# A change to a kernel

A Trainium2 kernel in raw Bass. Each change is traced through the code before it is run; then its result is given, and at the end why.

## The inputs

From the reference program:

~~~python
kernel_name = 'mk_conv_attn_hybrid_d2_conv_nchw128_1d9f73'
~~~

The reference program's inputs, by name, type and shape:

~~~text
x: float32 [4, 128, 64, 64]
L0_conv_pe: float32 [4096, 128]
L0_conv_norm_g: float32 [128]
L0_conv_norm_b: float32 [128]
L0_conv_conv1_w: float32 [128, 1, 3, 3]
L0_conv_conv1_b: float32 [128]
L0_conv_ca1_w: float32 [32, 128]
L0_conv_ca2_w: float32 [128, 32]
L0_conv_conv2_w: float32 [128, 1, 3, 3]
L0_conv_conv2_b: float32 [128]
L0_conv_head_w: float32 [1, 128]
L0_conv_head_b: float32 [1]
L0_conv_in_proj_w: float32 [512, 128]
L0_conv_conv1d_w: float32 [256, 4]
L0_conv_conv1d_b: float32 [256]
L0_conv_x_proj_w: float32 [40, 256]
L0_conv_dt_proj_w: float32 [256, 8]
L0_conv_dt_proj_b: float32 [256]
L0_conv_A_log: float32 [256, 16]
L0_conv_D: float32 [256]
L0_conv_out_proj_w: float32 [128, 256]
L1_attn_W_qkv: float32 [128, 384]
L1_attn_W_out: float32 [128, 128]
L1_attn_b_out: float32 [128]
L1_ffn_router_w: float32 [128, 8]
L1_ffn_router_b: float32 [8]
L1_ffn_expert_w: float32 [8, 128, 128]
L1_ffn_expert_b: float32 [8, 128]
~~~

## The kernel

This version passes the check below. Parts that the changes do not touch are left out, as marked.

~~~python
import numpy as np
import concourse.bass as bass
from concourse import mybir
from contextlib import ExitStack
F32, BF16, F16, I32 = mybir.dt.float32, mybir.dt.bfloat16, mybir.dt.float16, mybir.dt.int32
ALU, ACT, AX = mybir.AluOpType, mybir.ActivationFunctionType, mybir.AxisListType
B, C, H, W = 4, 128, 64, 64
L = H * W
PS = 4
NP_ = (H // PS) * (W // PS)
TT = NP_ // 128
OFF = PS * PS
NT = TT * OFF
DI, DS, DR, DC = 2 * C, 16, C // 16, 4
HD = DI // 128
CH = 512
NCH = L // CH
# ... lines 18 to 24 left out
class Chain:
    def __init__(self, eng, sem):
        self.eng, self.sem, self.n = eng, sem, 0
    def __call__(self, ins):
        self.n += 1
        ins.then_inc(self.sem, 1)
        self.eng.wait_ge(self.sem, self.n)
class Kernel:
# ... lines 33 to 38 stand in the diff
        self.group = sb("group", [128, 32, 4])
        self.wz = sb("wz", [128, DI])
        self.wx = sb("wx", [128, DI])
        self.taps = sb("taps", [128, HD, DC])
        self.xpw = sb("xpw", [128, HD, 128])
        self.dtw = sb("dtw", [128, DI])
        self.sel = sb("sel", [128, 32, 128], BF16)
        self.pick = sb("pick", [128, 2, HEADS, 128], F16)
        self.outw = sb("outw", [128, HD, C])
        self.wqkv = sb("wqkv", [128, 3 * C])
        self.wout = sb("wout", [128, C])
        self.expw = sb("expw", [128, NE, C])
        self.expb = sb("expb", [128, 4, C])
        self.routw = sb("routw", [128, NE])
        self.iota = sb("iota", [128, NP_], BF16)
        self.lower = sb("lower", [128, TT, NP_], BF16)
        self.rowmask = sb("rowmask", [128, NCH, 32], BF16)
        self.hwin = sb("hwin", [128, 33])
# ... lines 57 to 63 stand in the diff
        self.amat = sb("amat", [128, HD, DS])
        self.rtb = sb("rtb", [128, NE])
        self.rank8 = sb("rank8", [128, NE])
        self.perm = sb("perm", [128, TT, NP_])
        self.permt = sb("permt", [128, TT, NP_])
        self.hlast = sb("hlast", [128, DS, HD, 1])
        self.small = sb("small", [128, 160])
        self.flag = sb("flag", [1, 1], I32)
        self.R = sb("arena", [128, ARENA])
        self.ps = ctx.enter_context(nc.psum_tensor("ps", [128, 8 * CH], F32))
    def sem(self, name):
# ... lines 75 to 88 stand in the diff
    return v[:, y]
def patch_tiles(tiles, t, y):
    n = PS * 128
    at = (t * PS + y) * n
    return tiles[:, at:at + n].rearrange("p (x h w) -> p x h w", x=PS, w=W // PS)
def setup(k):
    nc, w = k.nc, k.ins
    loaded, zeroed, built = k.sem("weights_loaded"), k.sem("zeroed"), k.sem("masks_built")
# ... lines 97 to 103 stand in the diff
    pieces.append((k.cols[:, C_HB:C_HB + 1], w["L0_conv_head_b"].partition_broadcast(128)))
    pieces.append((k.convw[:, 0, :], w["L0_conv_conv1_w"].rearrange("c a y x -> c (a y x)")))
    pieces.append((k.convw[:, 1, :], w["L0_conv_conv2_w"].rearrange("c a y x -> c (a y x)")))
    pieces.append((k.wx[:, :], w["in_projT"][:, 0:DI]))
    pieces.append((k.wz[:, :], w["in_projT"][:, DI:2 * DI]))
    pieces.append((k.taps[:, :, :], w["L0_conv_conv1d_w"].rearrange("(h p) k -> p h k", h=HD)))
    pieces.append((k.outw[:, :, :], w["out_projT"].rearrange("(h p) c -> p h c", h=HD)))
    pieces.append((k.wqkv[:, :], w["L1_attn_W_qkv"]))
    pieces.append((k.wout[:, :], w["L1_attn_W_out"]))
    pieces.append((k.routw[:, :], w["L1_ffn_router_w"]))
    pieces.append((k.rtb[:, :], w["L1_ffn_router_b"].partition_broadcast(128)))
    pieces.append((k.expw[:, :, :], w["L1_ffn_expert_w"].rearrange("e d c -> d e c")))
# ... lines 116 to 123 stand in the diff
            late.append((k.xpw[:, h, 32 * g:32 * g + 32], w["x_projT"][h * 128:(h + 1) * 128, DR:DR + 2 * DS]))
    for h in range(HD):
        late.append((k.xpw[:, h, 96:96 + DR], w["x_projT"][h * 128:(h + 1) * 128, 0:DR]))
    late.append((k.dtw[96:96 + DR, :], w["dt_projT"]))
    for q in range(4):
        late.append((k.expb[32 * q:32 * q + NE, q, :], w["L1_ffn_expert_b"]))
    total = 16 * (len(pieces) + len(late))
# ... lines 131 to 136 stand in the diff
            for dst, src in late:
                sp.dma_start(dst, src, allow_slow_non_contiguous=True).then_inc(loaded, 16)
        @block.gpsimd
        def _(pool):
            step = Chain(pool, built)
            step(pool.memset(k.ident[:, :], 0.0))
            step(pool.affine_select(out=k.ident[:, :], in_=k.ident[:, :], compare_op=ALU.not_equal, fill=1.0,
# ... lines 144 to 166 left out
            step(pool.affine_select(out=v, in_=v, compare_op=ALU.not_equal, fill=1.0,
                                    base=0, pattern=[[-32, NCH // 2], [-1, 2], [0, 32]], channel_multiplier=1))
            step(pool.memset(k.owin[:, :], 0.0))
            step(pool.memset(k.owin[:, 1:2], 1.0))
            step(pool.memset(k.ones[:, :], 1.0))
            step(pool.memset(k.cols[:, C_ONE:C_ONE + 1], 1.0))
        @block.vector
        def _(dve):
            for t in (k.hwin[:, :], k.xpw[:, :, :], k.dtw[:, :], k.expb[:, :, :], k.small[:, :]):
                dve.memset(t, 0.0).then_inc(zeroed, 1)
        @block.scalar
        def _(act):
            step = Chain(act, k.sem("a_made"))
# ... lines 180 to 187 stand in the diff
    pad = [k.at(o, PW * PW).rearrange("p (h w) -> p h w", w=PW) for o in (PAD1_AT, PAD2_AT)]
    inner = [p[:, 1:H + 1, 1:W + 1] for p in pad]
    feat, sq, xp = k.at(FEAT_AT, L), k.at(SQ_AT, L), k.at(XP_AT, L)
    NG, PT, RG = 4, 4, H // 4
    S = k.small
    stats = S[:, 0:48].rearrange("p (n s) -> p n s", s=6)
    mv, g2, gm, rstd, t0, t1 = S[:, 48:50], S[:, 50:52], S[:, 52:53], S[:, 53:54], S[:, 54:55], S[:, 55:56]
    csum, ctot, hid, ca = S[:, 56:56 + NG], S[:, 64:65], S[0:C // 4, 65:66], S[:, 66:67]
    colv, rank = S[:, 68:70], S[:, 70:72]
    diag = k.at(DIAG_AT, 2 * PT * 128).rearrange("p (i t n) -> p i t n", i=2, t=PT)
    work = k.at(X1_AT, 4096)
# ... lines 199 to 205 stand in the diff
    csm, hmm, hre, amm, ca_s, sums, sq_s = (k.sem(n) for n in ("csum_ready", "hid_mm", "hid_relu", "att_mm", "att_ready", "channel_sums", "squares"))
    head, sigs, pv, bd_s, bc, pm, pt = (k.sem(n) for n in ("head_mm", "sigmoids", "pv_ready", "scores_spread", "scores_bcast", "perm_ready", "permt_mm"))
    vch, diag_s = k.sem("v_chain"), k.sem("diag_ready")
    def tap(i, g, j):
        return pad[i][:, RG * g + j // 3:RG * g + j // 3 + RG, j % 3:j % 3 + W]
    def pair(i, g):
        return (NG * i + g) % 3
    def group(t, g):
        return t[:, g * RG * W:(g + 1) * RG * W].rearrange("p (h w) -> p h w", w=W)
# ... lines 215 to 222 stand in the diff
                for y in range(PS):
                    for h in range(8):
                        sp.dma_start(dst[16 * h:16 * h + 16, t, y, :], pe_v[t, y, h]).then_inc(pe_in, 16)
            sp.wait_ge(pe_in, 16 * TT * PS * 8)
        @block.gpsimd
        def _(pool):
            for p in pad:
                pool.memset(p[:, 0:PW:PW - 1, :], 0.0).then_inc(border, 1)
                pool.memset(p[:, 1:H + 1, 0:PW:PW - 1], 0.0).then_inc(border, 1)
            pool.wait_ge(xn, 1)
            for t in range(TT):
                for y in range(PS):
                    pool.tensor_scalar(patch_tiles(xp, t, y), patch_order(x, t, y), gm, rstd, ALU.subtract, ALU.mult)\
                        .then_inc(k.sem("patches_ready"), 1)
        @block.vector
        def _(dve):
            step = Chain(dve, vch)
            for n in range(2):
# ... lines 241 to 248 stand in the diff
            dve.scalar_tensor_tensor(g2[:, 1:2], mv[:, 0:1], mv[:, 0:1], mv[:, 1:2], ALU.mult, ALU.add).then_inc(gn_in, 1)
            dve.wait_ge(gn_sum, 1)
            step(dve.tensor_copy(gm, k.bank(0, 1)))
            step(dve.tensor_tensor(t0, gm, gm, ALU.mult))
# ... lines 253 to 256 left out
            step(dve.tensor_tensor(t1, rstd, rstd, ALU.mult))
            step(dve.tensor_tensor(t1, t1, t0, ALU.mult))
            step(dve.tensor_scalar(t1, t1, -0.5, 1.5, ALU.mult, ALU.add))
            step(dve.tensor_tensor(rstd, rstd, t1, ALU.mult))
            dve.wait_ge(border, 4)
            dve.tensor_scalar(inner[0], x.rearrange("p (h w) -> p h w", w=W), gm, rstd, ALU.subtract, ALU.mult).then_inc(xn, 1)
            def taps(i, g):
                dve.wait_ge(conv, NG * i + g + 1)
                for j in range(PT, 9):
                    if j > PT:
                        dve.wait_ge(taps_s, (NG * i + g) * (9 - PT) + (j - PT))
                    ins = dve.scalar_tensor_tensor(group(feat, g), tap(i, g, j), k.convw[:, i, j:j + 1],
                                                   group(k.ps, pair(i, g)) if j == PT else group(feat, g), ALU.mult, ALU.add)
# ... lines 270 to 275 stand in the diff
            dve.tensor_tensor(rows[1], k.bank(7), rows[1], ALU.add).then_inc(pv, 1)
            taps(1, 0)
            dve.wait_ge(gelu[0], NG)
            step(dve.reduce_sum(ctot, csum, axis=AX.X))
# ... lines 280 to 282 left out
            dve.tensor_scalar(hid, k.bank(6, 1)[0:C // 4, :], 0.0, None, ALU.max).then_inc(hre, 1)
# ... lines 284 to 291 left out
            dve.scalar_tensor_tensor(bd, rows[0][:, 0:32].unsqueeze(1).broadcast_to([128, NCH, 32]), 1.0 / OFF,
# ... lines 293 to 295 left out
            for t in range(TT):
                step(dve.scalar_tensor_tensor(junk[:, 0:128], smb[:, 128 * t:128 * t + 128], 1.0, k.ident[:, :],
# ... lines 298 to 305 left out
        def _(act):
            act.wait_ge(gn_var, 1)
            act.activation(rstd, t0, ACT.Sqrt).then_inc(gn_std, 1)
            act.wait_ge(xn, 1)
            act.activation(sq.rearrange("p (h w) -> p h w", w=W), inner[0], ACT.Square).then_inc(sq_s, 1)
            act.wait_ge(border, 4)
            for g in range(NG):
                act.wait_ge(taps_s, (g + 1) * (9 - PT))
                act.activation(pad[1][:, 1 + RG * g:1 + RG * g + RG, 1:W + 1], group(feat, g), ACT.Gelu,
                               bias=k.cols[:, C_B1:C_B1 + 1], accum_out=csum[:, g:g + 1]).then_inc(gelu[0], 1)
            act.wait_ge(amm, 1)
            act.activation(ca, k.bank(7, 1), ACT.Sigmoid).then_inc(ca_s, 1)
            act.wait_ge(ca_s, 1)
            for g in range(NG):
# ... lines 320 to 325 stand in the diff
        @block.tensor
        def _(pe):
            pe.wait_ge(gn_in, 1)
# ... lines 329 to 342 left out
            def over_channels(bank, window, rhs):
                for a in range(2):
                    for b in range(NCH // 2):
# ... lines 346 to 357 left out
            pe.matmul(k.bank(6, 1)[0:C // 4, :], k.ca1[:, :], ctot, start=True, stop=True).then_inc(hmm, 1)
# ... lines 359 to 365 left out
            pe.matmul(k.bank(3, NP_), k.ones[:, :], bd.rearrange("p n q -> p (n q)"), start=True, stop=True).then_inc(bc, 1)
            for t in range(TT):
                pe.wait_ge(pm, t + 1)
                for u in range(TT):
                    last = pe.transpose(k.bank(4, 128, NP_ * u + 128 * t), k.perm[:, t, 128 * u:128 * u + 128], k.ident[:, :])
            last.then_inc(pt, 1)
    k.clear()
def sort_tokens(k):
    nc = k.nc
    xp, xt, pe_t = k.at(XP_AT, L), k.at(XT_AT, L), k.at(PE_AT, L)
    x1 = k.at(X1_AT, L)
    x1v = x1.rearrange("p (s o) -> p o s", o=OFF)
    tr, xtr, std, nrm, pmm, vch = (k.sem(n) for n in ("tr_done", "var_ready", "std_ready", "norm_done", "perm_mm", "v_chain"))
    st = k.at(FEAT_AT, NT * 6).rearrange("p (n s) -> p n s", s=6)
    mv = k.at(FEAT_AT + 192, NT * 2).rearrange("p (n s) -> p n s", s=2)
    rs = k.at(FEAT_AT + 256, NT)
    with nc.Block() as block:
        @block.tensor
        def _(pe):
            for i in range(NT):
                last = pe.transpose(k.ps[:, i * 128:(i + 1) * 128], xp[:, i * 128:(i + 1) * 128], k.ident[:, :])
                if i % 4 == 3:
                    last.then_inc(tr, 1)
            for o in range(0, OFF, 2):
                pe.wait_ge(nrm, NT)
                for oo in (o, o + 1):
                    for t in range(TT):
                        last = pe.matmul(k.bank(o // 2, NP_, (oo % 2) * NP_), xt[:, (t * OFF + oo) * 128:(t * OFF + oo + 1) * 128],
                                         k.perm[:, t, :], start=t == 0, stop=t == TT - 1)
                last.then_inc(pmm, 1)
        @block.vector
        def _(dve):
            step = Chain(dve, vch)
            for g in range(NT // 4):
                dve.wait_ge(tr, g + 1)
                step(dve.tensor_tensor(xt[:, g * CH:(g + 1) * CH], k.bank(g), pe_t[:, g * CH:(g + 1) * CH], ALU.add))
                for i in range(4 * g, 4 * g + 4):
                    dve.bn_stats(st[:, i, :], xt[:, i * 128:(i + 1) * 128]).then_inc(vch, 1)
                    step.n += 1
            dve.wait_ge(vch, step.n)
            for i in range(NT):
                dve.bn_aggr(mv[:, i, :], st[:, i, :]).then_inc(vch, 1)
                step.n += 1
            dve.wait_ge(vch, step.n)
            dve.tensor_scalar(rs, mv[:, :, 1], 1e-5, None, ALU.add).then_inc(xtr, 1)
            dve.wait_ge(std, 1)
            step(dve.reciprocal(rs, rs))
            for i in range(NT):
                dve.tensor_scalar(xt[:, i * 128:(i + 1) * 128], xt[:, i * 128:(i + 1) * 128], mv[:, i, 0:1], rs[:, i:i + 1],
                                  ALU.subtract, ALU.mult).then_inc(nrm, 1)
        @block.scalar
        def _(act):
            act.wait_ge(xtr, 1)
            act.activation(rs, rs, ACT.Sqrt).then_inc(std, 1)
            for g in range(OFF // 2):
                act.wait_ge(pmm, g + 1)
                act.activation(x1v[:, 2 * g:2 * g + 2, :], k.bank(g).rearrange("p (o s) -> p o s", o=2), ACT.Identity,
                               bias=k.cols[:, C_NB:C_NB + 1], scale=k.cols[:, C_G:C_G + 1]).then_inc(k.sem("x1_ready"), 1)
    k.clear()
XC_AT, SZ_AT, DBC_AT, XI_AT = 0, 8192, 16384, 20480
def project(k):
    nc = k.nc
    x1 = k.at(X1_AT, L)
# ... lines 429 to 434 left out
    with nc.Block() as block:
        @block.tensor
        def _(pe):
            def xproj(c):
                pe.wait_ge(xc_s, c * HD + HD)
                pe.wait_ge(xp_ev, c + 1)
                for h in range(HD):
                    last = pe.matmul(k.bank(4), k.xpw[:, h, :], xc[:, h, cols_of(c)], start=h == 0, stop=h == HD - 1)
                last.then_inc(xp_mm, 1)
            def inproj(c):
                for h in range(HD):
                    pe.wait_ge(xi_ev, c * HD + (h + 1))
                    pe.matmul(k.bank(h), k.wx[:, h * 128:(h + 1) * 128], x1[:, cols_of(c)], start=True, stop=True).then_inc(xi_mm, 1)
                for h in range(HD):
                    pe.wait_ge(z_ev, c * HD + (h + 1))
                    pe.matmul(k.bank(2 + h), k.wz[:, h * 128:(h + 1) * 128], x1[:, cols_of(c)], start=True, stop=True).then_inc(z_mm, 1)
            inproj(0)
            with pe.Fori(1, NCH) as c:
                inproj(c)
                xproj(c - 1)
            xproj(NCH - 1)
        @block.scalar
        def _(act):
            def keep_xi(c):
                for h in range(HD):
                    act.wait_ge(xi_mm, c * HD + (h + 1))
                    act.activation(xi[:, h, cols_of(c, CH, DC - 1)], k.bank(h), ACT.Copy).then_inc(xi_ev, 1)
            def silu_x(c):
                for h in range(HD):
                    act.wait_ge(tap_s, c * (HD * DC) + (HD * (DC - 1) + h + 1))
                    act.activation(xc[:, h, cols_of(c)], xc[:, h, cols_of(c)], ACT.Silu,
                                   bias=k.cols[:, C_CB + h:C_CB + h + 1]).then_inc(xc_s, 1)
            def silu_z(c):
                for h in range(HD):
                    act.wait_ge(z_mm, c * HD + (h + 1))
                    act.activation(sz[:, h, cols_of(c)], k.bank(2 + h), ACT.Silu).then_inc(z_ev, 1)
            def keep_dbc(c):
                act.wait_ge(xp_mm, c + 1)
                act.activation(dbc[:, cols_of(c)], k.bank(4), ACT.Copy).then_inc(xp_ev, 1)
            for s, n in ((xi_ev, HD), (z_ev, HD), (xp_ev, 1)):
                act.sem_inc(s, n)
            keep_xi(0)
            silu_z(0)
            with act.Fori(1, NCH) as c:
# ... lines 479 to 482 left out
            silu_x(NCH - 1)
            keep_dbc(NCH - 1)
        @block.vector
        def _(dve):
            dve.memset(xi[:, :, 0:DC - 1], 0.0).then_inc(k.sem("xi_pad"), 1)
            dve.wait_ge(k.sem("xi_pad"), 1)
            with dve.Fori(0, NCH) as c:
                dve.wait_ge(xi_ev, c * HD + (2 * HD))
                for t in range(DC):
                    for h in range(HD):
                        src, w, out = xi[:, h, cols_of(c, CH, t)], k.taps[:, h, t:t + 1], xc[:, h, cols_of(c)]
                        if t == 0:
                            dve.tensor_scalar(out, src, w, None, ALU.mult).then_inc(tap_s, 1)
                        else:
                            dve.wait_ge(tap_s, c * (HD * DC) + (HD * (t - 1) + h + 1))
                            dve.scalar_tensor_tensor(out, src, w, out, ALU.mult, ALU.add).then_inc(tap_s, 1)
    k.clear()
def cols_of(c, n=CH, at=0):
    return slice(c * n + at, (c + 1) * n + at) if isinstance(c, int) else bass.ds(c * n + at, n)
def scan(k):
# ... lines 503 to 506 left out
    at = [DBC_AT + L]
    def ring(n, cols=HD * CH):
        out = [k.at(at[0] + i * cols, cols) for i in range(n)]
        at[0] += n * cols
# ... lines 511 to 516 left out
    pieces = [t.bitcast(BF16) for t in ring(2, CH // 2)]
# ... lines 518 to 535 left out
    def chunks(prepare, body, eng):
# ... lines 537 to 539 left out
        with eng.Fori(1, NCH // 2 - 1) as cc:
            for q in range(2):
                body(cc * 2 + q, q, True)
        body(NCH - 2, 0, True)
        body(NCH - 1, 1, False)
    def first(c):
        return isinstance(c, int) and c == 0
    with nc.Block() as block:
        @block.tensor
        def _(pe):
            def prepare(c, q):
                if not first(c):
                    pe.wait_ge(rx_s, c * 2)
                for h in range(HD):
                    last = pe.matmul(k.bank(h), k.dtw[:, h * 128:(h + 1) * 128], dbc[:, cols_of(c)], start=True, stop=True)
                last.then_inc(dt_mm, 1)
            def total(c, s):
# ... lines 557 to 559 left out
                for h in range(HD):
                    last = pe.matmul(k.bank(6 + h), k.ident[:, :], halves(g[s % 4])[:, h, :], start=s == 0, stop=s == DS - 1)
                last.then_inc(y_mm, 1)
            def body(c, q, more):
                pe.wait_ge(pc_s, c * 1 + 1)
                for s in range(DS):
                    n = c * DS + s
                    pe.wait_ge(dbx_s, n + 1)
                    pe.matmul(k.bank(2 + s % 2), k.sel[:, s, :], pieces[q], start=True, stop=True).then_inc(b_mm, 1)
                    kind = pooled((s - 2) % DS)
                    pe.wait_ge(cs_s if kind else hv_s, count(kind, c, s - 2))
                    pe.matmul(k.bank(4 + s % 2), k.sel[:, DS + s, :], pieces[q], start=True, stop=True).then_inc(c_mm, 1)
# ... lines 572 to 578 left out
            for s in range(DS - 4, DS):
                total(NCH - 1, s)
        @block.scalar
        def _(act):
            def abs_exp(c):
                act.wait_ge(dt_mm, c * 1 + 1)
                for h in range(HD):
                    act.activation(halves(ab)[:, h, :], k.bank(h), ACT.Abs, bias=k.cols[:, C_DTB + h:C_DTB + h + 1]).then_inc(ab_s, 1)
                for h in range(HD):
                    act.activation(halves(rx)[:, h, :], k.bank(h), ACT.Relu, bias=k.cols[:, C_DTB + h:C_DTB + h + 1]).then_inc(rx_s, 1)
# ... lines 589 to 593 left out
            def high(c, q):
                act.activation(pieces[q][0:96, :], dbc[0:96, cols_of(c)], ACT.Copy).then_inc(hi_s, 1)
            def middle(c, q):
                act.wait_ge(r_s, c * 1 + 1)
                act.activation(pieces[q][0:64, :], rest[0:64, :], ACT.Copy).then_inc(mid_s, 1)
# ... lines 599 to 619 left out
        def _(pool):
            def wait(sem, value):
                pool.wait_ge(sem, value)
                pool.sem_inc(k.sem("pool_waits_met"), 1)
            def remainder(c, q):
                wait(hi_s, c * 1 + 1)
                pool.tensor_tensor(rest[0:64, :], dbc[0:64, cols_of(c)], pieces[q][0:64, :], ALU.subtract).then_inc(r_s, 1)
            def low(c, q):
                wait(mid_s, c * 1 + 1)
                pool.tensor_tensor(pieces[q][0:32, :], rest[0:32, :], pieces[q][0:32, :], ALU.subtract).then_inc(pc_s, 1)
            def softplus(c, q, part):
# ... lines 631 to 637 left out
                if part == 2:
                    wait(dt_s, c * 2 + 1)
                    pool.tensor_tensor(halves(u[q]), halves(dt[q]), xc[:, :, cols_of(c)], ALU.mult).then_inc(dt_s, 1)
# ... lines 641 to 655 left out
            def prepare(c, q):
# ... lines 657 to 661 left out
                pool.sem_inc(hl_s, DS)
                pool.sem_inc(hp_s, NP)
# ... lines 664 to 669 left out
        def _(dve):
# ... lines 671 to 718 left out
            dve.sem_inc(dbx_s, 2)
            dve.sem_inc(hv_s, NV)
            dve.sem_inc(cs_s, NP)
            dve.sem_inc(sc_s, 8)
            dve.sem_inc(fin_s, 1)
            dve.sem_inc(y_mm, 4)
# ... lines 725 to 727 left out
T_AT = 20480
def unsort(k, b):
    nc = k.nc
    y = k.at(SZ_AT, HD * L).rearrange("p (h n) -> p h n", h=HD)
    om, x, xp, t1 = k.at(DBC_AT, L), k.at(0, L), k.at(4096, L), k.at(T_AT, L)
    x_in, xp_s, o_mm, o_ev, t_mm = (k.sem(n) for n in ("x_in", "patches_ready", "outproj_mm", "outproj_read", "unsort_mm"))
    t_ev = k.sem("tokens_ready")
    with nc.Block() as block:
        @block.sync
        def _(sp):
            for i in range(4):
                sp.dma_start(x[:, i * 1024:(i + 1) * 1024], k.ins["x"][b, :, i * 1024:(i + 1) * 1024]).then_inc(x_in, 16)
        @block.gpsimd
        def _(pool):
            pool.wait_ge(x_in, 64)
            for t in range(TT):
                for r in range(PS):
                    pool.tensor_copy(patch_tiles(xp, t, r), patch_order(x, t, r)).then_inc(xp_s, 1)
        @block.tensor
        def _(pe):
            for i in range(NT):
                u, o = i // OFF, i % OFF
                for h in range(HD):
                    first = u * 128 * OFF + o
                    last = pe.matmul(k.ps[:, i * 128:(i + 1) * 128], y[:, h, first:first + 127 * OFF + 1:OFF], k.outw[:, h, :],
                                     start=h == 0, stop=h == HD - 1)
                if i % 4 == 3:
                    last.then_inc(o_mm, 1)
            pe.wait_ge(o_ev, NT // 4)
            for g in range(NT // 4):
                t, o4 = g // 4, g % 4
                for u in range(TT):
                    pe.matmul(k.bank(g), k.permt[:, u, t * 128:(t + 1) * 128], om[:, u * OFF * 128 + o4 * CH:u * OFF * 128 + (o4 + 1) * CH],
                              start=u == 0, stop=False)
                pe.wait_ge(xp_s, g + 1)
                for j in range(4):
                    last = pe.matmul(k.bank(g, 128, 128 * j), xp[:, g * CH + 128 * j:g * CH + 128 * j + 128], k.ident[:, :],
                                     start=False, stop=j == 3)
                last.then_inc(t_mm, 1)
        @block.scalar
        def _(act):
            for g in range(0, NT // 4):
                act.wait_ge(o_mm, g + 1)
                act.activation(om[:, g * CH:(g + 1) * CH], k.bank(g), ACT.Copy).then_inc(o_ev, 1)
        @block.vector
        def _(dve):
            for g in range(NT // 4):
                dve.wait_ge(t_mm, g + 1)
                dve.tensor_copy(t1[:, g * CH:(g + 1) * CH], k.bank(g)).then_inc(t_ev, 1)
                dve.wait_ge(t_ev, g + 1)
                tile_stats(k, dve, g, TN_AT, T_AT)
# ... lines 779 to 784 left out
def normalize(k, dve, act, tn_at, x_at, eps):
    x, tn = k.at(x_at, L), k.at(tn_at, L)
    S = k.small
# ... lines 788 to 805 left out
TN_AT, TNT_AT = 24576, 28672
QF_AT, KF_AT, KH_AT, KL_AT, QH_AT, QL_AT = 0, 4096, 8192, 10240, 40960, 24576
QS_AT, KS_AT, V_AT, SUM_AT, RL_AT = 0, 32768, 16384, 26624, 43008
S_MV, S_SSQ, S_MAX, S_SC, S_U, S_PART = 0, 100, 102, 104, 106, 112
def stack_heads(k, sp, to, high_at, low_at, high_groups, a, b, done):
    hi, lo = (k.at(at, L // 2).bitcast(F16) for at in (high_at, low_at))
    stack = k.at(to, 2 * L).bitcast(F16).rearrange("p (h n) -> p h n", h=HEADS)
    for g in range(4):
        src = hi if g in high_groups else lo
        for h in range(HEADS):
            sp.dma_start(stack[32 * g:32 * g + 32, h, a:b], src[32 * h:32 * h + 32, a:b]).then_inc(done, 16)
def qkv(k):
    nc = k.nc
    K_, Q_ = 0, 1
    tn, tnt = k.at(TN_AT, L), k.at(TNT_AT, L)
# ... lines 821 to 827 left out
    S = k.small
    ssq, mx, sc, u = (S[:, a:a + n] for a, n in ((S_SSQ, 2), (S_MAX, 2), (S_SC, 2), (S_U, 1)))
    part = S[:, S_PART:S_PART + 4 * NCH].rearrange("p (w m c) -> p w m c", w=2, m=2)
# ... lines 831 to 834 left out
    with nc.Block() as block:
        @block.tensor
        def _(pe):
            for i in range(NT):
                pe.wait_ge(tn_s, i + 1)
                last = pe.transpose(k.ps[:, i * 128:(i + 1) * 128], tn[:, i * 128:(i + 1) * 128], k.ident[:, :])
                if i % 4 == 3:
                    last.then_inc(tr, 1)
            for m in (K_, Q_):
                at = (1 - m) * C
                for c in range(NCH):
# ... lines 846 to 849 left out
                    pe.matmul(k.bank(c), k.wqkv[:, at:at + C], tnt[:, c * CH:(c + 1) * CH], start=True, stop=True).then_inc(mm, 1)
            for g in range(NG):
                pe.wait_ge(sq_s, NCH + g + 1)
                for i in range(4 * g, 4 * g + 4):
                    last = pe.matmul(k.ps[:, i * 128:(i + 1) * 128], tnt[:, i * 128:(i + 1) * 128], k.wqkv[:, 2 * C:3 * C], start=True, stop=True)
# ... lines 855 to 863 left out
            pe.matmul(k.bank(4, 1)[0:1, :], u, k.ones[:, 0:1], start=True, stop=True).then_inc(umm, 1)
        @block.scalar
        def _(act):
            def root(m):
                act.wait_ge(ss_s, m + 1)
                act.activation(sc[:, m:m + 1], ssq[:, m:m + 1], ACT.Sqrt).then_inc(root_s, 1)
            normalize(k, None, act, TN_AT, T_AT, 1e-5)
            for g in range(NG):
                act.wait_ge(tr, g + 1)
                act.activation(tnt[:, g * CH:(g + 1) * CH], k.bank(g), ACT.Copy).then_inc(tr_ev, 1)
            for m in (K_, Q_):
                for c in range(NCH):
                    act.wait_ge(mm, m * NCH + c + 1)
                    act.activation(full[m][:, c * CH:(c + 1) * CH], k.bank(c), ACT.Copy).then_inc(kept, 1)
                    act.activation(square[m][:, c * CH:(c + 1) * CH], k.bank(c), ACT.Square,
                                   accum_out=part[:, 0, m, c:c + 1]).then_inc(sq_s, 1)
                    if m == Q_ and c == 2:
                        root(K_)
            root(Q_)
            for g in range(NG):
                act.wait_ge(vmm, g + 1)
                act.activation(v[:, g * CH:(g + 1) * CH], k.bank(g), ACT.Copy).then_inc(vev, 1)
            act.wait_ge(split_s, 3)
            for h in range(HEADS):
                act.wait_ge(q0_mm, h + 1)
                act.activation(qstack[:, h, 0:CH], k.bank(h), ACT.Copy).then_inc(k.sem("q0_stacked"), 1)
        @block.vector
        def _(dve):
            normalize(k, dve, None, TN_AT, T_AT, 1e-5)
# ... lines 893 to 897 left out
            for m in (K_, Q_):
                for c in range(NCH):
                    dve.wait_ge(sq_s, m * NCH + c + 1)
                    dve.reduce_max(part[:, 1, m, c:c + 1], square[m][:, c * CH:(c + 1) * CH], axis=AX.X).then_inc(k.sem("maxima"), 1)
                dve.wait_ge(k.sem("maxima"), (m + 1) * NCH)
# ... lines 903 to 910 left out
                dve.wait_ge(kept, (m + 1) * NCH)
# ... lines 912 to 918 left out
            dve.tensor_scalar(k.flag[0:1, 0:1], k.bank(4, 1)[0:1, :], (SAFE / SCALE) ** 2 / C, None, ALU.is_gt).then_inc(k.sem("flag"), 1)
        @block.sync
        def _(sp):
            sp.wait_ge(split_s, 1)
            stack_heads(k, sp, KS_AT, KH_AT, KL_AT, (0, 2), 0, L, stacked)
            sp.wait_ge(stacked, 4 * HEADS * 16)
    k.clear()
def attend(k):
    qs, ks = (k.at(a, 2 * L).bitcast(F16).rearrange("p (h n) -> p h n", h=HEADS) for a in (QS_AT, KS_AT))
    v, ao = k.at(V_AT, L), k.at(TNT_AT, L)
# ... lines 929 to 939 left out
        before, p = (0, p + NPAIR) if p < 0 else (NA, p)
        return c * NA + (before + sum(i // 2 not in direct for i in range(p + 1)))
    def tensor(pe):
        def ones_by(c, j, t, start, stop):
            for h in range(HEADS):
                last = pe.matmul(k.ps[32 * h:32 * h + 32, LS * CH:(LS + 1) * CH], k.ones[:, 0:32],
# ... lines 946 to 961 left out
        def body(c, first):
            for j in range(NJ):
                for a in range(2):
                    p = 2 * j + a
                    pe.wait_ge(exp_s, c * NPAIR + (p + (2 if p in (1, NPAIR - 1) else 1)))
                    for e in range(2):
                        h = 2 * a + e
                        last = pe.matmul(k.bank(2 * group[p] + e), ks[:, h, j * 128:(j + 1) * 128],
                                         qs[:, h, cols_of(c)], start=True, stop=True)
# ... lines 971 to 982 left out
        with pe.Fori(1, NCH) as c:
            body(c, False)
        weigh(NCH - 1, NJ - 1)
        finish(NCH - 1)
    def scalar(act):
        act.sem_inc(exp_s, 3)
        with act.Fori(0, NCH) as c:
# ... lines 990 to 994 left out
    def vector(dve):
        dve.sem_inc(pv_s, 4)
        dve.sem_inc(acc_s, NA)
        dve.sem_inc(norm_s, 1)
        with dve.Fori(0, NCH) as c:
# ... lines 1000 to 1012 left out
            dve.tensor_tensor(ao[:, bass.ds(c * CH, CH)], k.bank(O), rl, ALU.mult).then_inc(norm_s, 1)
    return tensor, scalar, vector
def attend_guarded(k):
    qs, ks = (k.at(a, 2 * L).bitcast(F16).rearrange("p (h n) -> p h n", h=HEADS) for a in (QS_AT, KS_AT))
    v, ao = k.at(V_AT, L), k.at(TNT_AT, L)
# ... lines 1018 to 1027 left out
    def tensor(pe):
# ... lines 1029 to 1036 left out
        with pe.Fori(0, NCH) as c:
            pe.wait_ge(norm_s, c + 1)
            for r in range(NR):
                h, i = r // 4, r % 4
                pe.wait_ge(mb_s, c * NR + (r + 1))
                for g in range(NCH):
# ... lines 1043 to 1046 left out
                pe.matmul(k.bank(0, 128), k.ones[:, :], diag, start=True, stop=True).then_inc(spread_mm, 1)
# ... lines 1048 to 1061 left out
            for h in range(HEADS):
                last = pe.matmul(k.ps[32 * h:32 * h + 32, LS * CH:(LS + 1) * CH], k.ones[:, 0:32],
                                 acc[h // 2][:, (h % 2) * CH:(h % 2 + 1) * CH], start=True, stop=True, tile_position=(0, 32 * h))
            last.then_inc(l_mm, 1)
    def scalar(act):
        with act.Fori(0, NCH) as c:
# ... lines 1068 to 1070 left out
    def vector(dve):
        dve.sem_inc(mb_s, 1)
        dve.sem_inc(shift_s, 3)
        dve.sem_inc(pv_s, 2)
        dve.sem_inc(norm_s, 1)
        with dve.Fori(0, NCH) as c:
            for r in range(NR):
# ... lines 1078 to 1081 left out
                dve.tensor_scalar(diag, k.ident[:, :], mcol, None, ALU.mult).then_inc(diag_s, 1)
# ... lines 1083 to 1106 left out
            dve.wait_ge(l_s, c + 1)
            dve.wait_ge(pv_s, c * NJ + (NJ + 2))
            dve.tensor_tensor(ao[:, bass.ds(c * CH, CH)], k.bank(O), rl, ALU.mult).then_inc(norm_s, 1)
            dve.wait_ge(norm_s, c + 2)
# ... lines 1111 to 1131 stand in the diff
    k.clear()
def attention(k):
    guarded, bounded = attend_guarded(k), attend(k)
    with k.nc.Block() as block:
        @block.sync
        def _(sp):
            stack_heads(k, sp, QS_AT, QH_AT, QL_AT, (0, 1), CH, L, k.sem("q_rest"))
            sp.wait_ge(k.sem("q_rest"), 4 * HEADS * 16)
        @block.tensor
        def _(pe):
            need = pe.value_load(k.flag[0:1, 0:1], min_val=0, max_val=1)
            with pe.If(need == 1):
                guarded[0](pe)
            with pe.Else():
                bounded[0](pe)
            pe.drain()
        @block.scalar
        def _(act):
            need = act.value_load(k.flag[0:1, 0:1], min_val=0, max_val=1)
            with act.If(need == 1):
                guarded[1](act)
            with act.Else():
                bounded[1](act)
            act.drain()
        @block.vector
        def _(dve):
            need = dve.value_load(k.flag[0:1, 0:1], min_val=0, max_val=1)
            with dve.If(need == 1):
                guarded[2](dve)
            with dve.Else():
                bounded[2](dve)
            dve.drain()
    k.clear()
# ... lines 1165 to 1171 stand in the diff
    gpad = k.at(E0 + 2048, NT * 32).rearrange("p (i e) -> p i e", e=32)
    gt = k.at(E0 + 3072, 1024)
    cols = k.at(E0 + 4096, 256)
    m1, m2, den = (cols[:, i * NT:(i + 1) * NT] for i in range(3))
    prod = [k.at(E0 + 4352 + i * 1024, NE * C).rearrange("p (e c) -> p e c", e=NE) for i in range(4)]
    tn_s, tr, tr_ev, lg, lc, ex_s = (k.sem(n) for n in ("ln_done", "tr_done", "tnt_ready", "logits_mm", "logits_ready", "exp_done"))
    gp, gz, gtm, gte, bmm, bad = (k.sem(n) for n in ("gates_ready", "gates_zero", "gates_tr", "gates_out", "bias_mm", "bias_added"))
    emm, ml, hs, ts, fm, fe, out_s = (k.sem(n) for n in (
        "experts_mm", "weighted", "halved", "tile_added", "final_tr", "final_out", "stored"))
    NG = NT // 4
    def spread(col):
        return col.unsqueeze(2).broadcast_to([128, NT, NE])
    with nc.Block() as block:
        @block.tensor
        def _(pe):
            for i in range(NT):
                pe.wait_ge(tn_s, i + 1)
                last = pe.transpose(k.ps[:, i * 128:(i + 1) * 128], tn[:, i * 128:(i + 1) * 128], k.ident[:, :])
# ... lines 1190 to 1192 left out
            for i in range(NT):
                last = pe.matmul(k.bank(0, NE, NE * i), tnt[:, i * 128:(i + 1) * 128], k.routw[:, :], start=True, stop=True)
            last.then_inc(lg, 1)
            pe.wait_ge(gp, 1)
            for q in range(NT // 4):
                last = pe.transpose(k.bank(1 + q // 4, 128, 128 * (q % 4)), gpad[:, 4 * q:4 * q + 4, :].rearrange("p i e -> p (i e)"), k.ident[:, :])
# ... lines 1199 to 1204 left out
            for i in range(NT):
# ... lines 1206 to 1209 left out
                for hb in range(2):
                    last = pe.matmul(k.bank(2 * (i % 4) + hb), tnt[:, i * 128:(i + 1) * 128],
                                     k.expw[:, hb * 4:hb * 4 + 4, :].rearrange("p e c -> p (e c)"), start=True, stop=True)
                last.then_inc(emm, 1)
            for g in range(NG):
                pe.wait_ge(ml, NT)
                pe.wait_ge(ts, 2 * (4 * g + 4))
                for i in range(4 * g, 4 * g + 4):
                    last = pe.transpose(k.ps[:, i * 128:(i + 1) * 128], t1[:, i * 128:(i + 1) * 128], k.ident[:, :])
                last.then_inc(fm, 1)
        @block.scalar
        def _(act):
            normalize(k, None, act, TN_AT, T_AT, 1e-5)
            for g in range(NG):
                act.wait_ge(tr, g + 1)
                act.activation(tnt[:, g * CH:(g + 1) * CH], k.bank(g), ACT.Copy).then_inc(tr_ev, 1)
            act.wait_ge(lc, 1)
            act.activation(small["ex"], small["tmp"], ACT.Exp).then_inc(ex_s, 1)
            act.wait_ge(gtm, 1)
            act.activation(gt, k.ps[:, CH:3 * CH], ACT.Copy).then_inc(gte, 1)
            for g in range(NG):
                act.wait_ge(fm, g + 1)
                act.activation(patch_order(img, g // PS, g % PS), k.bank(g).rearrange("p (x h w) -> p x h w", x=PS, w=W // PS), ACT.Copy).then_inc(fe, 1)
        @block.gpsimd
        def _(pool):
            pool.memset(gpad, 0.0).then_inc(gz, 1)
            for i in range(NT):
                pool.wait_ge(ml, i + 1)
                t = prod[i % 4]
                pool.tensor_tensor(t[:, 0:4, :], t[:, 0:4, :], t[:, 4:8, :], ALU.add).then_inc(hs, 1)
                pool.wait_ge(hs, 2 * i + 1)
                pool.tensor_tensor(t[:, 0:2, :], t[:, 0:2, :], t[:, 2:4, :], ALU.add).then_inc(hs, 1)
        @block.vector
        def _(dve):
            normalize(k, dve, None, TN_AT, T_AT, 1e-5)
# ... lines 1245 to 1268 left out
            for g in range(NG):
                dve.wait_ge(bmm, g + 1)
                dve.tensor_tensor(t1[:, g * CH:(g + 1) * CH], t1[:, g * CH:(g + 1) * CH], k.bank(g), ALU.add).then_inc(bad, 1)
            def finish(i):
                dve.wait_ge(hs, 2 * i + 2)
                t = prod[i % 4]
                tile = t1[:, i * 128:(i + 1) * 128]
# ... lines 1276 to 1279 left out
            for i in range(NT):
# ... lines 1281 to 1283 left out
                dve.tensor_tensor(prod[i % 4], k.bank(2 * (i % 4), 2 * CH).rearrange("p (e c) -> p e c", e=NE),
                                  gate[:, i, :].unsqueeze(2).broadcast_to([128, NE, C]), ALU.mult).then_inc(ml, 1)
                if i >= 3:
                    finish(i - 3)
            for i in range(NT - 3, NT):
# ... lines 1289 to 1300 stand in the diff
        setup(k)
        with nc.Fori(0, B) as b:
            score(k, b)
            sort_tokens(k)
            project(k)
            scan(k)
            unsort(k, b)
# ... lines 1308 to 1313 stand in the diff
}
def kernel(**inputs):
    import concourse.bacc as bacc
    from concourse.bass_utils import run_bass_kernel_spmd
    arrays = {n: np.ascontiguousarray(a) for n, a in inputs.items() if n not in TRANSPOSED.values()}
    arrays["x"] = arrays["x"].reshape(B, C, L)
# ... lines 1320 to 1323 left out
    ins = {n: nc.dram_tensor(n, a.shape, mybir.dt.from_np(a.dtype), kind="ExternalInput").ap() for n, a in arrays.items()}
    out = nc.dram_tensor("out", (B, C, L), F32, kind="ExternalOutput").ap()
    program(nc, ins, out)
    r = run_bass_kernel_spmd(nc, [arrays], core_ids=[0])
    return r.results[0]["out"].reshape(B, C, H, W)
~~~

## The check

Each version is built for the chip and then run in the instruction-level simulator with its race detector on. The run must end, and the outputs must be finite and agree with the reference within bounds. A version can fail by a data race, a semaphore race, a deadlock, NaN or inf, wrong values, a read of memory that it has not written, or a refusal by the build. The simulator fills memory that was never written with NaN and refuses most reads of bytes that still belong to an earlier tile. The race detector takes semaphore waits and drains, with what follows from them, as order. Queue order serves between TensorE's matmuls and transposes, except in the row-tile case below; on another engine it does not order a compute instruction's write after an earlier compute instruction's read, whatever the distance. It also counts as data races, when nothing orders them, two engines on one PSUM bank and 32-partition quadrant, reads included; two matmuls from different row tiles of one tiling mode into one bank and quadrant; and two Pool instructions in which different Q7 cores both read or both write the same 16 partitions, the cores being counted from each operand's start partition. A wait on an engine's compute instruction covers its earlier compute instructions. Most reads of SBUF or PSUM bytes last written under another tensor's name are refused, padding included.

## Change 1, to the kernel above

~~~diff
--- before.py
+++ after.py
@@ -33,6 +33,7 @@
     def __init__(self, nc, ctx, ins, out, batches=B):
         self.nc, self.ctx, self.ins, self.out, self.batches = nc, ctx, ins, out, batches
         self.sems = {}
+        self.sem("stored")
         def sb(name, shape, dt=F32):
             return ctx.enter_context(nc.sbuf_tensor(name, shape, dt))
         self.ident = sb("ident", [128, 128])
@@ -57,7 +58,6 @@
         self.owin = sb("owin", [128, 33])
         self.ca1 = sb("ca1", [128, C // 4])
         self.ca2 = sb("ca2", [C // 4, C])
-        self.brow = sb("brow", [1, 4, C])
         self.ones = sb("ones", [128, 128])
         self.cols = sb("cols", [128, 64])
         self.convw = sb("convw", [128, 2, 9])
@@ -75,14 +75,18 @@
         if name not in self.sems:
             self.sems[name] = self.ctx.enter_context(self.nc.semaphore(name))
         return self.sems[name]
-    def clear(self):
-        nums = [s.num for s in self.sems.values()]
-        self.nc.all_engine_barrier(sems_to_clear=range(min(nums), max(nums) + 1))
+    def clear(self, but=0):
+        nums = sorted(s.num for s in self.sems.values())
+        self.nc.all_engine_barrier(sems_to_clear=range(nums[but], nums[-1] + 1))
+    def load_x(self, sp, b, done):
+        for i in range(4):
+            sp.dma_start(self.at(X_AT + i * L // 4, L // 4), self.ins["x"][b, :, i * L // 4:(i + 1) * L // 4]).then_inc(done, 16)
+        sp.wait_ge(done, 64)
     def bank(self, n, cols=CH, at=0):
         return self.ps[:, n * CH + at:n * CH + at + cols]
     def at(self, off, n):
         return self.R[:, off:off + n]
-C_B1, C_B2, C_G, C_NB, C_HB, C_CB, C_DTB, C_D, C_ONE = 0, 1, 2, 3, 4, 5, 7, 9, 11
+C_B1, C_B2, C_G, C_NB, C_HB, C_CB, C_DTB, C_D, C_ONE, C_BO = 0, 1, 2, 3, 4, 5, 7, 9, 11, 12
 def patch_order(image, t, y):
     rows = H // TT
     v = image[:, t * rows * W:(t + 1) * rows * W].rearrange("p (h y w x) -> p y x h w", y=PS, w=W // PS, x=PS)
@@ -97,7 +101,7 @@
     pieces = []
     def col(name, at):
         return (k.cols[:, at:at + 1], w[name].rearrange("(p a) -> p a", a=1))
-    pieces += [col("L0_conv_conv1_b", C_B1), col("L0_conv_conv2_b", C_B2), col("L0_conv_norm_g", C_G), col("L0_conv_norm_b", C_NB)]
+    pieces += [col("L0_conv_conv1_b", C_B1), col("L0_conv_conv2_b", C_B2), col("L0_conv_norm_g", C_G), col("L0_conv_norm_b", C_NB), col("L1_attn_b_out", C_BO)]
     for n, at in (("L0_conv_conv1d_b", C_CB), ("L0_conv_dt_proj_b", C_DTB), ("L0_conv_D", C_D)):
         for h in range(HD):
             pieces.append((k.cols[:, at + h:at + h + 1], w[n][h * 128:(h + 1) * 128].rearrange("(p a) -> p a", a=1)))
@@ -116,8 +120,6 @@
     pieces.append((k.ca1[:, :], w["ca1T"]))
     pieces.append((k.ca2[:, :], w["ca2T"]))
     pieces.append((k.amat[:, :, :], w["L0_conv_A_log"].rearrange("(h p) s -> p h s", h=HD)))
-    for q in range(4):
-        pieces.append((k.brow[0:1, q, :], w["L1_attn_b_out"].rearrange("(a c) -> a c", a=1)))
     late = [(k.hwin[:, 1:2], w["L0_conv_head_w"].rearrange("a c -> c a"))]
     for g in range(3):
         for h in range(HD):
@@ -131,6 +133,8 @@
     with nc.Block() as block:
         @block.sync
         def _(sp):
+            sp.sem_inc(k.sem("stored"), 32)
+            k.load_x(sp, 0, k.sem("x_in"))
             for dst, src in pieces:
                 sp.dma_start(dst, src, allow_slow_non_contiguous=True).then_inc(loaded, 16)
             sp.wait_ge(zeroed, 5)
@@ -180,8 +184,8 @@
             act.wait_ge(loaded, total)
             step(act.activation(k.amat[:, :, :], k.amat[:, :, :], ACT.Exp))
             step(act.mul(k.amat[:, :, :], k.amat[:, :, :], -1.0))
-    k.clear()
-X_AT, PAD1_AT, PAD2_AT, FEAT_AT, SQ_AT, XT_AT, PE_AT, X1_AT, XP_AT, DIAG_AT = 0, 4096, 8704, 13312, 17408, 21504, 25600, 29696, 33800, 37896
+    k.clear(but=1)
+X_AT, PAD1_AT, PAD2_AT, FEAT_AT, SQ_AT, XT_AT, PE_AT, X1_AT, XP_AT, DIAG_AT = 39936, 4096, 8704, 13312, 17408, 21504, 25600, 29696, 33800, 37896
 def score(k, b):
     nc = k.nc
     x = k.at(X_AT, L)
@@ -199,7 +203,7 @@
     rows = [work[:, i * CH:(i + 1) * CH] for i in range(6)]
     bd = work[:, 3072:3072 + NP_].rearrange("p (n q) -> p n q", q=32)
     smb, junk = work[:, 3328:3328 + NP_], work[:, 3584:3584 + NP_]
-    x_in, pe_in = [k.sem("x_in%d" % i) for i in range(4)], k.sem("pe_in")
+    pe_in, stored = k.sem("pe_in"), k.sem("stored")
     border, gn_in, gn_sum, gn_var, gn_std, xn = (k.sem(n) for n in ("borders_zero", "gn_in", "gn_sum", "gn_var", "gn_std", "xn_ready"))
     conv, taps_s = k.sem("conv_mm"), k.sem("taps_added")
     gelu = [k.sem("gelu1_done"), k.sem("gelu2_done")]
@@ -215,8 +219,6 @@
     with nc.Block() as block:
         @block.sync
         def _(sp):
-            for i in range(4):
-                sp.dma_start(x[:, i * 1024:(i + 1) * 1024], k.ins["x"][b, :, i * 1024:(i + 1) * 1024]).then_inc(x_in[i], 16)
             pe_v = k.ins["pe"].rearrange("(t h y w x) c -> t y h w (x c)", t=TT, y=PS, w=W // PS, x=PS)
             dst = k.at(PE_AT, L).rearrange("p (t y n) -> p t y n", t=TT, y=PS)
             for t in range(TT):
@@ -241,8 +243,6 @@
                 for t in range(PT):
                     dve.tensor_scalar(diag[:, n, t, :], k.ident[:, :], k.convw[:, n, t:t + 1], None, ALU.mult).then_inc(diag_s, 1)
             for n in range(NCH):
-                if n % 2 == 0:
-                    dve.wait_ge(x_in[n // 2], 16)
                 step(dve.bn_stats(stats[:, n, :], x[:, n * CH:(n + 1) * CH]))
             step(dve.bn_aggr(mv, stats))
             step(dve.tensor_copy(g2[:, 0:1], mv[:, 0:1]))
@@ -270,6 +270,7 @@
                     ins.then_inc(taps_s, 1)
             for g in range(NG):
                 taps(0, g)
+            dve.wait_ge(stored, 32)
             dve.wait_ge(sums, 2)
             step(dve.tensor_copy(rows[0], k.bank(6)))
             step(dve.scalar_tensor_tensor(rows[1], rows[0], -1.0 / C, rows[0], ALU.mult, ALU.mult))
@@ -320,6 +321,7 @@
                 act.wait_ge(taps_s, (NG + g + 1) * (9 - PT))
                 act.activation(group(feat, g), group(feat, g), ACT.Gelu, scale=ca, bias=k.cols[:, C_B2:C_B2 + 1]).then_inc(gelu[1], 1)
             act.wait_ge(head, 1)
+            act.wait_ge(stored, 32)
             act.activation(rows[2], k.bank(6), ACT.Sigmoid, bias=k.cols[:, C_HB:C_HB + 1]).then_inc(sigs, 1)
             act.wait_ge(pv, 1)
             act.activation(rows[3], rows[1], ACT.Sigmoid, scale=10.0 / (C - 1)).then_inc(sigs, 1)
@@ -1111,21 +1113,28 @@
     return tensor, scalar, vector
 def attention_out(k):
     nc = k.nc
-    t1, ao = k.at(T_AT, L), k.at(TNT_AT, L)
-    o_mm, t_s = k.sem("outproj_mm"), k.sem("tokens_ready")
+    t1, ao, ot = k.at(T_AT, L), k.at(TNT_AT, L), k.at(0, L)
+    o_mm, o_ev, t_mm, t_s = k.sem("outproj_mm"), k.sem("outproj_ready"), k.sem("tokens_tr"), k.sem("tokens_ready")
     with nc.Block() as block:
         @block.tensor
         def _(pe):
+            for c in range(NCH):
+                pe.matmul(k.bank(c), k.wout[:, :], ao[:, cols_of(c)], start=True, stop=True).then_inc(o_mm, 1)
             for g in range(NT // 4):
-                pe.matmul(k.bank(g), k.ones[0:1, :], k.brow[0:1, :, :].rearrange("a q c -> a (q c)"), start=True, stop=False)
+                pe.wait_ge(o_ev, g + 1)
                 for i in range(4):
                     at = g * CH + 128 * i
-                    last = pe.matmul(k.bank(g, 128, 128 * i), ao[:, at:at + 128], k.wout[:, :], start=False, stop=i == 3)
-                last.then_inc(o_mm, 1)
+                    last = pe.transpose(k.bank(g, 128, 128 * i), ot[:, at:at + 128], k.ident[:, :])
+                last.then_inc(t_mm, 1)
+        @block.scalar
+        def _(act):
+            for c in range(NCH):
+                act.wait_ge(o_mm, c + 1)
+                act.activation(ot[:, cols_of(c)], k.bank(c), ACT.Identity, bias=k.cols[:, C_BO:C_BO + 1]).then_inc(o_ev, 1)
         @block.vector
         def _(dve):
             for g in range(NT // 4):
-                dve.wait_ge(o_mm, g + 1)
+                dve.wait_ge(t_mm, g + 1)
                 dve.tensor_tensor(t1[:, g * CH:(g + 1) * CH], t1[:, g * CH:(g + 1) * CH], k.bank(g), ALU.add).then_inc(t_s, 1)
                 dve.wait_ge(t_s, g + 1)
                 tile_stats(k, dve, g, TN_AT, T_AT)
@@ -1165,7 +1174,7 @@
     attention_out(k)
 def ffn(k, b):
     nc = k.nc
-    t1, tn, tnt, img = k.at(T_AT, L), k.at(TN_AT, L), k.at(0, L), k.at(4096, L)
+    t1, tn, tnt, img = k.at(T_AT, L), k.at(TN_AT, L), k.at(0, L), k.at(28672, L)
     E0 = 8192
     names = ("ex", "c1", "oh1", "e2", "oh2", "gate", "tmp")
     small = {n: k.at(E0 + i * 256, NT * NE).rearrange("p (i e) -> p i e", e=NE) for i, n in enumerate(names)}
@@ -1289,12 +1298,13 @@
                 finish(i)
         @block.sync
         def _(sp):
+            with sp.If(b < B - 1):
+                k.load_x(sp, (b + 1) % B, k.sem("x_in"))
             sp.wait_ge(fe, NG // 2)
             sp.dma_start(k.out[b, :, 0:L // 2], img[:, 0:L // 2]).then_inc(out_s, 16)
             sp.wait_ge(fe, NG)
             sp.dma_start(k.out[b, :, L // 2:L], img[:, L // 2:L]).then_inc(out_s, 16)
-            sp.wait_ge(out_s, 32)
-    k.clear()
+    k.clear(but=1)
 def program(nc, ins, out):
     with ExitStack() as ctx:
         k = Kernel(nc, ctx, ins, out)
@@ -1308,6 +1318,10 @@
             qkv(k)
             attention(k)
             ffn(k, b)
+        with nc.Block() as block:
+            @block.sync
+            def _(sp):
+                sp.wait_ge(k.sem("stored"), 32)
 TRANSPOSED = {
     "in_projT": "L0_conv_in_proj_w", "out_projT": "L0_conv_out_proj_w", "x_projT": "L0_conv_x_proj_w",
     "dt_projT": "L0_conv_dt_proj_w", "ca1T": "L0_conv_ca1_w", "ca2T": "L0_conv_ca2_w",
~~~

### Trace

1. The hunks in order.
- `Kernel.__init__` creates semaphore `stored` first. `brow` goes.
- `clear(but=0)` sorts the semaphore numbers and skips the first `but`. `load_x` issues four DMAs to `X_AT` and waits for 64. `C_BO` = 12 is added.
- `setup` loads `b_out` into column 12, adds 32 to `stored`, loads x of batch 0, and ends with `clear(but=1)`.
- `X_AT` moves from 0 to 39936.
- `score` drops its x load, the `x_in0..3` semaphores and the DVE waits on them. It gains `wait_ge(stored, 32)` on DVE and on ACT.
- `attention_out` computes the transposed product per chunk, biases it on ACT into `ot` (0..4096), transposes it back on PE, then adds.
- In `ffn`, `img` moves from 4096 to 28672. SP prefetches the next x under `If(b < B - 1)`, the wait for `out_s` goes, and the block ends with `clear(but=1)`.
- `program` ends with a wait for `stored`.

2. Does `stored` count correctly across clears? In `setup`, `sem_inc` gives 32 and `clear(but=1)` leaves out the lowest number. `stored` is the first semaphore made, so with ascending allocation it is the one spared. In `score(0)`, DVE and ACT pass at 32, and the `k.clear()` at its end uses but=0 and zeroes `stored`. The clears up to `ffn` find it at 0. In `ffn`, two DMAs add 16 each and the clear skips it. `score(1)` waits for 32 and then clears after both waits. After batch 3 nothing clears it, and SP waits for the full 32. Each clear is behind waits for the full count, so no increment is still in flight. The count closes.

3. Is x ready without the removed waits? In `setup`, `load_x` ends with `sp.wait_ge(done, 64)` before the block's barrier. In `ffn` the same wait stands inside the If, again before `clear`. `bn_stats` in `score` comes after that barrier. Batches 1, 2 and 3 are fetched at b = 0, 1, 2, and b = 3 fetches nothing. `x_in` is also used in `unsort`, where it reaches 64 and is cleared before `ffn`. The waits taken out are replaced.

4. Where does x now lie? It covers 39936..44032. In `score`, diag is 37896 + 1024 = 38920 and XP ends at 37896, so nothing printed there overlaps x. In `ffn`, the printed ranges are tnt 0..4096, small items and prod 8192..16640, t1 20480..24576, tn 24576..28672, and img 28672..32768. None touches x. `ARENA` is left out. `RL_AT` = 43008 plus 512 columns already reaches 43520 if it holds one chunk. Whether the arena reaches 44032 cannot be read here, so that stays open.

5. Is the new output projection right? `matmul(bank(c), wout, ao[:, chunk c])` gives wout.T @ ao, with output channels on partitions and tokens as columns. ACT adds the per-partition column `C_BO`, which is the channel bias, and writes `ot`. PE transposes 128-column blocks, giving tokens on partitions and channels as columns, which is the layout of t1. The bias was loaded in `setup`, behind `act.wait_ge(loaded, total)` and the barrier, and `total` counts `len(pieces)`. The values agree.

6. Are its banks ordered? PE writes bank c and `o_mm` becomes c+1, then ACT reads it and `o_ev` becomes c+1. PE waits for g+1 before writing bank g again, for g = 0, 3 and 7 alike. DVE waits `t_mm` g+1 before it reads bank g. ACT is finished with bank g by then, since PE's wait on `o_ev` carries that order to DVE. `ot` takes the old QS space, whose users are behind the attention barrier. No conflict follows.

7. What is still in flight when `ffn` ends? SP issues `dma_start(k.out[b, :, 0:L // 2], img[:, 0:L // 2])`, reading 28672..30720, and the second half, reading 30720..32768. No wait follows. The barrier gathers engines, and the DMAs' completion is told by `stored`. The Trainium skill's DMA page says the completion semaphore is the ordering available, and that placing two DMAs on one queue is no substitute. So in `score(b+1)` both source ranges must stay untouched until the stores are known complete, as by a wait for `stored` at 32.

8. Which accesses in `score` write 28672..32768? `work` is `k.at(X1_AT, 4096)`, 29696..33792. DVE writes `rows[0]` after `dve.wait_ge(stored, 32)`. ACT writes `rows[2]` after its own wait, and `rows[3]` after that. The printed row writes are therefore guarded. The next candidate is PE_AT.

9. `PE_AT` = 25600 with L = 4096 columns covers 25600..29696. Its last 1024 columns, 28672..29696, are the first 1024 columns of `img`. The writer is SP: `dst = k.at(PE_AT, L).rearrange("p (t y n) -> p t y n", t=TT, y=PS)` with TT = 256/128 = 2, PS = 4 and n = 512.
- First trip, t=0, y=0: 25600..26112, clear of img.
- Middle trip, t=1, y=0: 27648..28160, clear.
- t=1, y=2: 28672..29184, inside the source of the first store.
- Last, t=1, y=3: 29184..29696, inside as well.

10. Could a wait stand before these writes? The hunk prints the SP block from `def _(sp):` through `pe_v`, `dst`, and `for t in range(TT):`, and the next printed lines run on to `sp.dma_start(dst[16 * h:16 * h + 16, t, y, :], ...)`. There is no `wait_ge(stored, ...)` on SP. The waits on DVE and ACT hold back only those engines, and SP's first wait in the block is for `pe_in`, after all the loads.

11. Might the shared queue order the store's read before the write? The store spans 128 partitions, eight per SDMA engine. A pe load spans 16 partitions and spreads one per engine. So for most partitions the read of a byte and its overwrite are on different SDMA engines, which nothing orders. The detector takes waits and drains as order. The pair is an unordered read of `img` and write of the pe table from batch 1 onward. Batch 0 is free of it, since no store has been issued.

12. Weighing. Semaphore counts, the x prefetch and the rewritten projection hold in the printed lines. The arena's end and the builder's handling of `(b + 1) % B` are unseen. The finding is certain in happens-before terms: in `score(1)` the pe loads for t=1, y=2..3 overwrite SBUF columns 28672..29696 while the output store of batch 0 may still read them. The forecast is a data race.

Verdict before the run: it fails with a data race (chance of passing: 6 in 100).

### Result

The version failed with a data race.

~~~text
RaceCondition: Single-core race (core 0)
WRITE(arena) without proper synchronization with prior op READ(arena) that updates stored to 16, but this WRITE only waited on stored >= 0 since its last clear or decrement (32 increments before that are not counted). Both are SDMA packets (numbered per (queue, engine) ring, over the whole run, in the order their producers registered them): prior is packets on HWDGE queue of SP (qSPDynamicHW) engines 0,1,2,3,4,5,6,7,8,9,10,11,12,13,14,15 (#148 on engine 0); current is packets on HWDGE queue of SP (qSPDynamicHW) engines 0,1,2,3,4,5,6,7,8,9,10,11,12,13,14,15 (#198 on engine 0): the two DMAs spra [cut]
Prior Instruction I-10990 :  SP DMACopy out=[dt.float32@out_set:R[SP_tmp_10988][[4096, 128], [1, 2048]], R64[SP_bcreg1_lo:SP_bcreg1_hi]] in=[dt.float32@arena_set+28672:[[44032, 128], [1, 2048]], R64[SP_bcreg1_lo:SP_bcreg1_hi]] queue=qSPDynamicHW mode=Copy oob_is_err=True cce_op=AluOpType.bypass single_packet=False ant_dge_precooked=True  update:S[stored]+=16
Current Instruction I-268 :  SP DMACopy out=[dt.float32@arena_set+28672:[[44032, 16], [1, 512]]] in=[dt.float32@pe_set+278528:[[512, 16], [1, 512]]] queue=qSPDynamicHW mode=Copy oob_is_err=True cce_op=AluOpType.bypass single_packet=False ant_dge_precooked=True  update:S[pe_in]+=16
~~~

## Trying a fix

Steps 9 to 11 found this fault: the prior store I-10990 reads 2048 columns from 28672, and I-268 writes 512 there, the pe load for t=1, y=2. SP needs `stored` at 32 before that load; a wait there leaves the six earlier load groups free.

~~~diff
--- before.py
+++ after.py
@@ -224,4 +224,6 @@
             for t in range(TT):
                 for y in range(PS):
+                    if (t, y) == (1, 2):
+                        sp.wait_ge(stored, 32)
                     for h in range(8):
                         sp.dma_start(dst[16 * h:16 * h + 16, t, y, :], pe_v[t, y, h]).then_inc(pe_in, 16)
~~~

Both loads that reach past column 28672, y=2 and y=3 of t=1, now follow the completed stores. Batch 0 passes on the 32 from `setup`, later batches on the two stores, and `stored` is cleared only at the barrier ending `score`, so no deadlock is due. The message gives the arena 44032 columns, which just holds x. What remains is a second fault in left-out lines or in the prefetch, which the early stop may have hidden. Chance of passing: 88 in 100.

The patched version passed the check.

The run confirms that the fault is gone and no second one shows in the simulator; the patched version was not run on a chip. The patch cures it, giving up only the overlap of the last two load groups with the stores. A wait before the `t` loop would also do, but hold all eight. "Both loads" are two groups of eight DMAs. "Cleared only" is false: each plain `k.clear()` resets `stored`.

## Why change 1 failed

The deciding rule is the Trainium skill's DMA page: nothing orders DMAs across the 16 engines, so a shared queue does not order two DMAs whose packets are spread over them, and a wait for the completion semaphore does. Within one ring, that is one queue of one DMA engine, a later packet's write does come after an earlier packet's read; here most partitions are read by the store on one engine and written by the pe load on another. Before the change two things protected these lines: `img` lay at 4096, away from the pe table, and `sp.wait_ge(out_s, 32)` ended the block of `ffn`. A chip could thus store pe values in place of the output (not run).

The trace in hindsight. The forecast was right. Steps 9 to 11 decided it: the load groups inside the first store's source, the missing `stored` wait on SP, and the read and the overwrite of a byte on different DMA engines. Step 4 left the arena's end open on a left-out line; the message prints a row of 44032, and x ends at 39936 + 4096 = 44032, so it fits. The doubt about `(b + 1) % B` is settled for the builder and simulator, since the patched version passes with it. Step 8 judged only the printed writes into `work`; the patched version keeps their waits, and its run reported no race on the left-out ones.

To carry over. When a store's completion wait is moved into the next iteration, list every later writer of the source columns, DMA loads on the same queue included, and check that each writer is ordered after the store's completion, as by a wait for the store's semaphore at its full count, on its own engine or on one that it has synchronized with since; a DMA on the same queue needs no such wait where every shared byte is read and written on the same DMA engine, that is within one ring.
